# A change to a kernel

A Trainium2 kernel in raw Bass. Each change is traced through the code before it is run; then its result is given, and at the end why.

## The inputs

From the reference program:

~~~python
kernel_name = 'mk_flamingo_gated_d2_seqx_r4_b09ec0'
~~~

The reference program's inputs, by name, type and shape:

~~~text
x: float32 [32, 256, 256]
ctx_1024: float32 [32, 120, 256]
mask_BxS2_bf1: bool [32, 120]
g_xattn: float32 [2]
g_ffn: float32 [2]
L0_xattn_g_x: float32 [256]
L0_xattn_b_x: float32 [256]
L0_xattn_g_l: float32 [256]
L0_xattn_b_l: float32 [256]
L0_xattn_w_q: float32 [256, 512]
L0_xattn_w_kv: float32 [256, 1024]
L0_xattn_w_out: float32 [512, 256]
L0_xattn_g_o: float32 [256]
L0_xattn_b_o: float32 [256]
L0_ffn_Wr: float32 [256, 8]
L0_ffn_br: float32 [8]
L0_ffn_W1: float32 [8, 256, 1024]
L0_ffn_b1: float32 [8, 1024]
L0_ffn_W2: float32 [8, 1024, 256]
L0_ffn_b2: float32 [8, 256]
L1_xattn_Wq: float32 [256, 256]
L1_xattn_bq: float32 [256]
L1_xattn_Wk: float32 [256, 256]
L1_xattn_bk: float32 [256]
L1_xattn_Wv: float32 [256, 256]
L1_xattn_bv: float32 [256]
L1_xattn_Wo: float32 [256, 256]
L1_xattn_bo: float32 [256]
L1_ffn_Wr: float32 [256, 8]
L1_ffn_router_bias: float32 [8]
L1_ffn_Wg: float32 [4, 256, 128]
L1_ffn_Wu: float32 [4, 256, 128]
L1_ffn_Wd: float32 [4, 128, 256]
L1_ffn_conv_w: float32 [4, 1, 256]
L1_ffn_conv_b: float32 [256]
~~~

## The kernel

This version passes the check below. Parts that the changes do not touch are left out, as marked.

~~~python
from contextlib import ExitStack
import numpy as np
import concourse.bass as bass
from concourse import mybir
F32 = mybir.dt.float32
F32R = mybir.dt.float32r
BF16 = mybir.dt.bfloat16
U8 = mybir.dt.uint8
U16 = mybir.dt.uint16
U32 = mybir.dt.uint32
ALU = mybir.AluOpType
ACT = mybir.ActivationFunctionType
# ... lines 13 to 38 left out
def batches(eng, step, tail=1):
# ... lines 40 to 62 left out
def attend(nc, t, keep):
    ctx = ExitStack()
    with ctx:
# ... lines 66 to 123 left out
        stats2 = sb("a_stats2", [P, QT, 6])
        mv2 = sb("a_mv2", [P, QT, 2])
        var2 = sb("a_var2", [P, QT])
        nm2 = sb("a_nm2", [P, QT])
        rs2 = sb("a_rs2", [P, QT])
        sh2 = sb("a_sh2", [P, QT])
        x2h = sb("a_x2h", [P, 2, QT, D])
        rT = sb("a_rT", [P, KD, S])
        lg = sb("a_lg", [P, QT, E0])
        lmax = sb("a_lmax", [P, QT])
        le = sb("a_le", [P, QT, E0])
        lsum = sb("a_lsum", [P, QT])
        pr = sb("a_pr", [P, QT, E0])
        top = sb("a_top", [P, QT, E0])
        topi = sb("a_topi", [P, QT, E0], U32)
        topf = sb("a_topf", [P, QT, 2])
        oh = sb("a_oh", [P, QT, 2, E0])
        ohs = sb("a_ohs", [P, QT, E0], BF16)
        at_e = sb("a_at_e", [P, QT, 2, E0])
        pos = sb("a_pos", [P, QT, 2])
        at_b = sb("a_at_b", [P, QT, 2, E0])
        base = sb("a_base", [P, QT, 2])
        kept = sb("a_kept", [P, QT, 2])
        slot = sb("a_slot", [P, QT, 2])
        slot_s = sb("a_slot_s", [P, QT, 2])
        wsel = sb("a_wsel", [P, QT, 2])
        sidx = sb("a_sidx", [P, 2, QT * 2], U32)
        score = [pb(f"a_score{i}", [P, 512]) for i in range(3)]
        turned = pb("a_turned", [P, 2, 512])
        work = [pb(f"a_work{i}", [P, 512]) for i in range(2)]
        values = pb("a_values", [P, 512])
        SCORE_AT = ((0, 1), (2, 0), (1, 2), (0, 1), (2, 0), (1, 2), (0, 1), (0, 2))
        LOGITS_U, COUNTS_U = 1, 4
        logit_at = score[SCORE_AT[LOGITS_U][0]][:, 3 * P:3 * P + QT * E0]
        count_at = score[SCORE_AT[COUNTS_U][0]][:, 3 * P:3 * P + QT * E0]
        w_in = [sem(f"a_w_in{i}") for i in range(3)]
        first_in, small_in = sem("a_first_in"), sem("a_small_in")
        w_high, w_low = sem("a_w_high"), sem("a_w_low")
        const_ok = sem("a_const_ok")
        const_g = sem("a_const_g")
        waited = sem("a_waited")
        gate_ok = sem("a_gate_ok")
        zero_ok = sem("a_zero_ok")
        zeroed = sem("a_zeroed")
        xn_in = [sem(f"a_xn_in{i}") for i in range(2)]
        cn_in = [sem(f"a_cn_in{i}") for i in range(2)]
        xr_in = [sem(f"a_xr_in{i}") for i in range(2)]
        stats_ok, mv_ok, var_ok, rs_ok, xh_ok = (sem("a_" + s) for s in
                                                 ("stats_ok", "mv_ok", "var_ok", "rs_ok", "xh_ok"))
        xT_ok, cT_ok, kvx_ok, kvc_ok = (sem("a_" + s) for s in ("xT_ok", "cT_ok", "kvx_ok", "kvc_ok"))
        kvin_high, kvin_low = sem("a_kvin_high"), sem("a_kvin_low")
        proj_ok, proj_high, proj_low = (sem("a_" + s) for s in ("proj_ok", "proj_high", "proj_low"))
        mrow_ok, score_a, score_b, nmax_ok = (sem("a_" + s) for s in ("mrow_ok", "score_a", "score_b", "nmax_ok"))
        exp_ok, rden_ok, norm_ok = (sem("a_" + s) for s in ("exp_ok", "rden_ok", "norm_ok"))
        turned_ok, prob_high, prob_low = (sem("a_" + s) for s in ("turned_ok", "prob_high", "prob_low"))
        ctxv_ok, att_high, att_low = (sem("a_" + s) for s in ("ctxv_ok", "att_high", "att_low"))
        out_ok, stats1_ok, mv1_ok, var1_ok, rs1_ok = (sem("a_" + s) for s in
                                                      ("out_ok", "stats1_ok", "mv1_ok", "var1_ok", "rs1_ok"))
        y1_ok, xb_ok, x1_ok = (sem("a_" + s) for s in ("y1_ok", "xb_ok", "x1_ok"))
        x1_out = [sem(f"a_x1_out{i}") for i in range(2)]
        stats2_ok, mv2_ok, var2_ok, rs2_ok, x2h_ok = (sem("a_" + s) for s in
                                                      ("stats2_ok", "mv2_ok", "var2_ok", "rs2_ok", "x2h_ok"))
        rT_ok, rT_out, logit_ok, count_ok = (sem("a_" + s) for s in ("rT_ok", "rT_out", "logit_ok", "count_ok"))
        soft, le_ok, route = (sem("a_" + s) for s in ("soft", "le_ok", "route"))
        sent = keep["sent"]
        N_SOFT = 14
# ... lines 190 to 196 stand in the diff
        def projection(p, u, plane):
            kind, i = UNITS[u]
            bank = work[BANK[u]]
            if kind == "q":
                return bank[:].rearrange("p (m s) -> p m s", m=2), qT[:, p, plane, 2 * i:2 * i + 2], DH ** -0.5
            if kind == "k":
                return bank[:, 0:NKV], kT[:, p, plane, i], 1.0
            rows = C if i == 2 else P
            return (bank[0:rows].rearrange("p (m v d) -> p m v d", m=KI, v=2),
                    vo[0:rows, p, plane, i, :, 0:3:2], 1.0)
        def turned_at(a):
            return turned[:, a, 0:3 * P].rearrange("p (j q) -> p j q", j=3)
        def prob_at(m, i, plane, a):
            return prob2[:, m % 2, plane, a, :, i * P:(i + 1) * P]
        def known(b, lo, hi):
            return not isinstance(b, int) or lo <= b < hi
        ctx.callback(zero_semaphores, nc, sems)
        block = ctx.enter_context(nc.Block())
        def all_steps(eng, step):
            step(0, 0)
            step(1, 1)
            with eng.Fori(1, B // 2 - 1) as pair:
                step(pair * 2, 0)
                step(pair * 2 + 1, 1)
            for b in range(B - 2, B + 2):
                step(b, b % 2)
        def flags(b):
            return known(b, 0, B), known(b, 0, B - 1), known(b, 0, B - 2), known(b, 1, B + 1), known(b, 2, B + 2)
        @block.sync
        def _(eng):
            def load(b, p):
                at_least(eng, xh_ok, 3 * (b - 1))
                eng.dma_start(xn[:, p], t["x"][bass.ds(b, 1)].rearrange("o (k p) d -> p (o k) d", p=P)) \
                    .then_inc(xn_in[p], 16)
                eng.dma_start(cn[0:C, p], t["ctx"][bass.ds(b, 1)].rearrange("o c d -> c (o d)")) \
                    .then_inc(cn_in[p], 16)
            load(0, 0)
            eng.dma_start(ident[:], t["ident"]).then_inc(first_in, 16)
            for i, name in enumerate(("g_l", "b_l", "g_x", "b_x")):
                eng.dma_start(aff[:, i], t[name]).then_inc(first_in, 16)
            eng.dma_start(stage_q, t["w_q"].rearrange("(k p) n -> p k n", p=P)).then_inc(w_in[0], 16)
            eng.dma_start(stage_kv[:], t["w_kv"].rearrange("(k p) n -> p k n", p=P)).then_inc(w_in[1], 16)
            load(1, 1)
            small = [(tri[:].bitcast(U16), t["tri"]),
                     (firstrow[:].bitcast(U16), t["firstrow"]), (iota_e[:], t["iota_e"]), (slot0[:], t["slot0"]),
                     (mask_u8[:], t["mask"].partition_broadcast(P)),
                     (go[:], t["g_o"].partition_broadcast(P)), (bo[:], t["b_o"].partition_broadcast(P)),
                     (br[:], t["br"].partition_broadcast(P)),
                     (gate[:, 0:2], t["g_xattn"].partition_broadcast(P)),
                     (gate[:, 2:4], t["g_ffn"].partition_broadcast(P)),
                     (wr[:], t["Wr0"].rearrange("(k p) n -> p k n", p=P))]
            assert len(small) == N_SMALL
            for dst, src in small:
                eng.dma_start(dst, src).then_inc(small_in, 16)
            eng.dma_start(stage_o, t["w_out"].rearrange("(k p) n -> p k n", p=P)).then_inc(w_in[2], 16)
            eng.wait_ge(w_low, 2)
            for n in range(KD):
                eng.dma_start(stage_kv[:, n], t["W1"][0, n * P:(n + 1) * P]).then_inc(keep["w1_loaded"], 16)
            eng.wait_ge(zero_ok, 1)
            rows = P * 10
            with eng.Fori(0, E0 * SLOTS // rows) as n:
                eng.dma_start(t["slots"][bass.ts(n, rows)].rearrange("(p r t) d -> p r (t d)", p=P, t=2),
                              zeros.unsqueeze(1).to_broadcast([P, 5, 2 * D])) \
                    .then_inc(zeroed, 16)
            def step(b, p):
                at_least(eng, x1_ok, QT * (b - 1))
# ... lines 263 to 273 left out
            store(B - 1, 1)
            for p in range(2):
                eng.wait_ge(x1_out[p], 16 * (B // 2))
        @block.gpsimd
        def _(eng):
            nc.gpsimd.memset(zeros, 0.0).then_inc(zero_ok, 1)
            nc.gpsimd.memset(minus_half[:], -0.5).then_inc(const_g, 1)
            nc.gpsimd.memset(var[:], 1.0).then_inc(const_g, 1)
            nc.gpsimd.memset(nm[:], 0.0).then_inc(const_g, 1)
            eng.wait_ge(const_g, 3)
            def rsqrt(b, mean_var, mean_var_ok, n, v, v_ok, r, r_ok, scales, minus_mean=None, shift=None):
                per = len(scales) * (1 if shift is None else 2)
                of_r = 1 if shift is None else 2
                eng.wait_ge(mean_var_ok, n * (b + 1))
                by_itself(eng, waited)
                for lo, hi, rows, mul, add in scales:
                    nc.gpsimd.tensor_scalar(v[0:rows, lo:hi], mean_var[0:rows, lo:hi, 1], mul, add,
                                            ALU.mult, ALU.add).then_inc(v_ok, 1)
                    if shift is not None:
                        nc.gpsimd.tensor_scalar(minus_mean[0:rows, lo:hi], mean_var[0:rows, lo:hi, 0], -1.0, 0.0,
                                                ALU.mult, ALU.add).then_inc(v_ok, 1)
                eng.wait_ge(v_ok, per * (b + 1))
                nc.gpsimd.tensor_tensor(r[:], v[:], minus_half[:, 0:v.shape[1]], ALU.pow).then_inc(r_ok, 1)
                if shift is not None:
                    eng.wait_ge(r_ok, of_r * b + 1)
                    nc.gpsimd.tensor_tensor(shift[:], minus_mean[:], r[:], ALU.mult).then_inc(r_ok, 1)
            def norm0(b):
                at_least(eng, xh_ok, 3 * b)
                rsqrt(b, mv, mv_ok, 3, var, var_ok, rs, rs_ok,
                      ((0, 2, P, 1.0 + EPS, EPS * EPS), (2, 3, C, 1.0, EPS)), nm, sh)
            def normalise(b, u):
                eng.wait_ge(rden_ok, NG * b + u + 1)
                nc.gpsimd.tensor_tensor(prob[:, u % 2], prob[:, u % 2],
                                        rden[:, u % 2].unsqueeze(2).to_broadcast([P, 2, NKV]), ALU.mult) \
                    .then_inc(norm_ok, 1)
            def residual(b, p):
                eng.wait_ge(xr_in[p], 16 * (b // 2 + 1))
                at_least(eng, x1_ok, QT * b)
                nc.gpsimd.tensor_tensor(xb[:], xr[:, p], bo[:].unsqueeze(1).to_broadcast([P, QT, D]),
                                        ALU.add).then_inc(xb_ok, 1)
            def norm1(b):
                at_least(eng, x1_ok, QT * b)
                rsqrt(b, mv1, mv1_ok, QT, var1, var1_ok, rs1, rs1_ok, ((0, QT, P, 1.0, EPS),))
            def norm2(b):
                at_least(eng, x2h_ok, QT * b)
                rsqrt(b, mv2, mv2_ok, QT, var2, var2_ok, rs2, rs2_ok, ((0, QT, P, 1.0, EPS),), nm2, sh2)
            def dispatch(b, p, n):
                if n == 0:
                    eng.wait_ge(route, N_ROUTE * (b + 1))
                    eng.wait_ge(x2h_ok, QT * (b + 1))
                    by_itself(eng, waited)
                nc.gpsimd.indirect_dma_start(
                    out=t["slots"], out_offset=bass.IndirectOffsetOnAxis(ap=sidx[:, p, n:n + 1], axis=0),
                    in_=x2h[:, p, n // 2], in_offset=None, bounds_check=E0 * SLOTS - 1,
                    oob_is_err=False).then_inc(sent[p], 16)
            norm0(0)
            norm0(1)
            eng.wait_ge(zeroed, 16 * (E0 * SLOTS // (P * 10)))
            eng.wait_ge(const_ok, N_CONST)
            def step(b, p):
                has_b, has_n, has_t, has_r, has_s = flags(b)
                n, q, r, s = b + 1, 1 - p, b - 1, b - 2
                for u in range(NG):
                    if u == 0 and has_r:
                        normalise(r, NG - 1)
                    if u > 0 and has_b:
# ... lines 340 to 350 stand in the diff
                    if u == 7 and has_s:
                        for k in (1, 2, 3):
                            dispatch(s, p, k)
            all_steps(eng, step)
            for p in range(2):
                eng.wait_ge(sent[p], 16 * 2 * QT * (B // 2))
        @block.scalar
        def _(eng):
            eng.wait_ge(w_in[0], 16)
            nc.scalar.activation(wq[:, 0], stage_q, ACT.Copy).then_inc(w_high, 1)
            eng.wait_ge(w_in[1], 16)
            nc.scalar.activation(wkv[:, 0], stage_kv[:], ACT.Copy).then_inc(w_high, 1)
            eng.wait_ge(first_in, 16 * N_FIRST)
            def standardise(b, p):
                eng.wait_ge(rs_ok, 2 * (b + 1))
                at_least(eng, xT_ok, b)
                at_least(eng, cT_ok, b)
                for k in range(QT):
                    nc.scalar.activation(xh[:, k], xn[:, p, k], ACT.Identity, scale=rs[:, k:k + 1],
                                         bias=sh[:, k:k + 1]).then_inc(xh_ok, 1)
                nc.scalar.activation(xh[0:C, 2], cn[0:C, p], ACT.Identity, scale=rs[0:C, 2:3],
                                     bias=sh[0:C, 2:3]).then_inc(xh_ok, 1)
            def affine_x(b):
                eng.wait_ge(xT_ok, b + 1)
                at_least(eng, kvin_low, 2 * b - 1)
                for k in range(KD):
                    nc.scalar.activation(kvin[:, k, C:NKV], work[0][:, k * S:(k + 1) * S], ACT.Identity,
                                         bias=aff[:, 1, k:k + 1], scale=aff[:, 0, k:k + 1]).then_inc(kvx_ok, 1)
            def affine_c(b):
                eng.wait_ge(cT_ok, b + 1)
                at_least(eng, kvin_low, 2 * b)
                for k in range(KD):
                    nc.scalar.activation(kvin[:, k, 0:C], values[:, k * C:(k + 1) * C], ACT.Identity,
                                         bias=aff[:, 3, k:k + 1], scale=aff[:, 2, k:k + 1]).then_inc(kvc_ok, 1)
            def kvin_higher(b, p, part):
                lo, hi, made = ((C, NKV, kvx_ok), (0, C, kvc_ok))[part]
                eng.wait_ge(made, KD * (b + 1))
                at_least(eng, proj_ok, NU * (b - 1))
                nc.scalar.activation(kvin2[:, p, 0, :, lo:hi], kvin[:, :, lo:hi], ACT.Copy).then_inc(kvin_high, 1)
            def high(b, p, u):
                eng.wait_ge(proj_ok, NU * b + u + 1)
                src, dst, scale = projection(p, u, 0)
                if u in (unit("k", 0), unit("q", 1)):
                    at_least(eng, score_a, NG * (b - 1))
                    at_least(eng, score_b, NG * (b - 1))
                if u == unit("v", 2):
                    at_least(eng, ctxv_ok, KI * (b - 1))
                nc.scalar.activation(dst, src, ACT.Copy, scale=scale).then_inc(proj_high, 1)
            def exps(b, u):
                at_least(eng, turned_ok, 2 * (NG * b + u - 1))
                for a in range(2):
                    eng.wait_ge(nmax_ok, 2 * (NG * b + u) + a + 1)
                    nc.scalar.activation(prob[:, u % 2, a], score[SCORE_AT[u][a]][:, 0:NKV], ACT.Exp,
                                         bias=nmax[:, u % 2, a:a + 1],
                                         accum_out=den[:, u % 2, a:a + 1]).then_inc(exp_ok, 1)
            def turned_high(b, u):
                m, i = u // 2, u % 2
                if i == 0:
                    at_least(eng, ctxv_ok, KI * b + m - 1)
                for a in range(2):
                    eng.wait_ge(turned_ok, 2 * (NG * b + u) + a + 1)
                    nc.scalar.activation(prob_at(m, i, 0, a), turned_at(a), ACT.Copy).then_inc(prob_high, 1)
            def att_higher(b, m):
                eng.wait_ge(ctxv_ok, KI * b + m + 1)
                at_least(eng, out_ok, b)
                nc.scalar.activation(att2[:, 0, m], values[:, 0:S], ACT.Copy).then_inc(att_high, 1)
# ... lines 417 to 448 left out
            def step(b, p):
                has_b, has_n, has_t, has_r, has_s = flags(b)
                n, q, r, s = b + 1, 1 - p, b - 1, b - 2
                for u in range(NG):
                    if u == 0 and has_b:
# ... lines 454 to 456 left out
                    if u == 1 and has_r:
                        att_higher(r, 2)
                    if u == 2 and has_n:
# ... lines 460 to 462 left out
                    if u == 3 and has_r:
                        att_higher(r, 3)
                    if u == 5 and has_b:
                        att_higher(b, 0)
                    if u == 6 and has_n:
                        high(n, q, unit("q", 1))
                    if u == 7 and has_t:
                        affine_x(b + 2)
                    if u == 7 and has_b:
                        att_higher(b, 1)
                    if u < 2:
                        if has_r:
                            turned_high(r, NG - 2 + u)
                    elif has_b:
                        turned_high(b, u - 2)
                    if u == 0 and has_b:
                        high(b, p, unit("v", 2))
                    if u == 1 and has_b:
                        high(b, p, unit("v", 0))
                    if u == 2 and has_b:
                        high(b, p, unit("v", 1))
                    if has_n and u in (4, 5, 6):
                        high(n, q, unit("k", u - 4))
                    if u == 7 and has_n:
                        high(n, q, unit("q", 0))
                    if has_b:
                        exps(b, u)
                    if u == 0 and has_n:
                        kvin_higher(n, q, 0)
                    if u == 2 and has_n:
                        kvin_higher(n, q, 1)
                    if u == 5 and has_t:
                        standardise(b + 2, p)
                    if u == 6 and has_r:
# ... lines 497 to 499 left out
        def _(eng):
# ... lines 501 to 516 left out
            def lower(b, p, u):
                eng.wait_ge(proj_high, NU * b + u + 1)
                src, dst, scale = projection(p, u, 1)
                high = projection(p, u, 0)[1].bitcast(F32)
                if scale == 1.0:
                    low = nc.vector.tensor_tensor(dst, src, high, ALU.subtract)
                else:
                    low = nc.vector.scalar_tensor_tensor(dst, src, scale, high, ALU.mult, ALU.subtract)
                low.then_inc(proj_low, 1)
# ... lines 526 to 530 left out
            def row_max(b, u):
                for a, done in ((0, score_a), (1, score_b)):
                    eng.wait_ge(done, NG * b + u + 1)
                    nc.vector.tensor_reduce(nmax[:, u % 2, a:a + 1], score[SCORE_AT[u][a]][:, 0:NKV], AX.X,
                                            ALU.max, negate=True).then_inc(nmax_ok, 1)
            def over_sum(b, u):
                eng.wait_ge(exp_ok, 2 * (NG * b + u + 1))
                nc.vector.reciprocal(rden[:, u % 2], den[:, u % 2]).then_inc(rden_ok, 1)
# ... lines 539 to 617 left out
                assert step == N_SOFT
            def counts_in(b):
                eng.wait_ge(soft, N_SOFT * (b + 1))
                eng.wait_ge(count_ok, b + 1)
                if known(b, 0, B - 2):
                    eng.wait_ge(score_a, NG * (b + 2) + COUNTS_U + 1)
                counts = count_at.rearrange("p (t e) -> p t e", t=QT)
                nc.vector.tensor_tensor(at_e[:], oh[:], counts.unsqueeze(2).to_broadcast([P, QT, 2, E0]),
                                        ALU.mult).then_inc(route, 1)
            def place(b, p):
                step = 1
                def then(*instructions):
                    nonlocal step
                    step += len(instructions)
                    for instruction in instructions:
                        instruction.then_inc(route, 1)
                    eng.wait_ge(route, N_ROUTE * b + step)
                at_least(eng, sent[p], 16 * 2 * QT * (b // 2))
                first_row = slot0[:, bass.ds(b, 1)].rearrange("p o e -> p (o e)")
                then(nc.vector.tensor_tensor(at_b[:].rearrange("p t k e -> p (t k) e"),
                                             oh[:].rearrange("p t k e -> p (t k) e"),
                                             first_row.unsqueeze(1).to_broadcast([P, QT * 2, E0]), ALU.mult))
                then(nc.vector.reduce_sum(pos[:], at_e[:], AX.X),
                     nc.vector.reduce_sum(base[:], at_b[:], AX.X))
                then(nc.vector.tensor_scalar(kept[:], pos[:], float(CAP), None, ALU.is_lt),
                     nc.vector.scalar_tensor_tensor(slot[:], pos[:], float(CAP - 1), base[:], ALU.min, ALU.add))
                then(nc.vector.tensor_scalar(slot_s[:], kept[:], -float(NOWHERE), float(NOWHERE), ALU.mult, ALU.add),
                     nc.vector.tensor_tensor(wsel[:], top[:, :, 0:2], kept[:], ALU.mult))
                then(nc.vector.tensor_tensor(sidx[:, p], slot[:].rearrange("p t k -> p (t k)"),
                                             slot_s[:].rearrange("p t k -> p (t k)"), ALU.add),
                     nc.vector.tensor_scalar(keep["weight"][:, bass.ds(b, 1)].rearrange("p o n -> p (o n)"),
                                             wsel[:].rearrange("p t k -> p (t k)"), tgate[:, 2:3], None, ALU.mult),
                     nc.vector.tensor_copy(keep["row"][:, bass.ds(b, 1)].rearrange("p o n -> p (o n)"),
                                           slot[:].rearrange("p t k -> p (t k)")))
                assert step == N_ROUTE
            stat(0, 0)
            nc.vector.memset(turned[:], 0.0).then_inc(const_ok, 1)
            nc.vector.memset(vo[:, :, :, :, :, 1].bitcast(F32), 0.0).then_inc(const_ok, 1)
            stat(1, 1)
            def weights_lower(n, both, whole):
                eng.wait_ge(w_high, n + 1)
                nc.vector.tensor_tensor(both[:, 1], whole, both[:, 0].bitcast(F32), ALU.subtract) \
                    .then_inc(w_low, 1)
            weights_lower(0, wq, stage_q)
            weights_lower(1, wkv, stage_kv[:])
            kvin_lower(0, 0, 0)
            kvin_lower(0, 0, 1)
            eng.wait_ge(small_in, 16 * N_SMALL)
            mask_line(0, 0)
            for u in range(unit("k", 3)):
                lower(0, 0, u)
            eng.wait_ge(gate_ok, 1)
            nc.vector.tensor_scalar(go[:], go[:], tgate[:, 0:1], None, ALU.mult).then_inc(const_ok, 1)
            nc.vector.tensor_scalar(bo[:], bo[:], tgate[:, 0:1], None, ALU.mult).then_inc(const_ok, 1)
            nc.vector.tensor_copy(keep["gate"][:], tgate[:]).then_inc(const_ok, 1)
            weights_lower(2, wo, stage_o)
            eng.wait_ge(const_ok, N_CONST)
            def step(b, p):
                has_b, has_n, has_t, has_r, has_s = flags(b)
                n, q, r, s = b + 1, 1 - p, b - 1, b - 2
                for u in range(NG):
                    if u == 0 and has_b:
                        lower(b, p, unit("k", 3))
                    if u == 1 and has_r:
                        att_lower(r, 2)
                    if u == 3 and has_r:
# ... lines 684 to 696 stand in the diff
                            turned_low(r, NG - 2 + u)
                    elif has_b:
                        turned_low(b, u - 2)
                    if u == LOGITS_U and has_s:
                        logits_in(s)
                    if u == COUNTS_U and has_s:
# ... lines 703 to 721 stand in the diff
                        kvin_lower(n, q, 0)
                    if u == 2 and has_s:
                        choose(s)
                    if u == 3 and has_n:
                        kvin_lower(n, q, 1)
                    if u == 3 and has_t:
                        stat(b + 2, p)
                    if u == 5 and has_r:
                        out_norm(r, q)
                        x1_stat(r, q)
                    if u == 6 and has_s:
                        place(s, p)
                    if u == 6 and has_n:
                        mask_line(n, q)
            all_steps(eng, step)
        @block.tensor
        def _(eng):
            def turn_x(b):
                eng.wait_ge(xh_ok, 3 * (b + 1))
                at_least(eng, proj_low, NU * (b - 1) + unit("k", 2) + 1)
                for k in range(KD):
                    for i in range(QT):
                        last = nc.tensor.transpose(work[0][:, k * S + i * P:k * S + (i + 1) * P],
                                                   xh[:, i, k * P:(k + 1) * P], ident[:])
                last.then_inc(xT_ok, 1)
            def turn_c(b):
                eng.wait_ge(xh_ok, 3 * (b + 1))
                at_least(eng, kvc_ok, KD * b)
                at_least(eng, att_low, KI * (b - 2) + 3)
                for k in range(KD):
                    last = nc.tensor.transpose(values[:, k * C:(k + 1) * C],
                                               xh[0:C, 2, k * P:(k + 1) * P], ident[0:C, 0:C])
                last.then_inc(cT_ok, 1)
            def project(b, p, u):
                kind, i = UNITS[u]
                if u == unit("k", 0):
                    eng.wait_ge(kvin_low, 2 * (b + 1))
                    at_least(eng, proj_low, NU * b)
                elif u == unit("q", 1):
                    at_least(eng, y1_ok, QT * (b - 1))
                    if isinstance(b, int) and b == 1:
                        eng.wait_ge(proj_low, unit("v", 2) + 1)
                elif u == unit("k", 2):
                    eng.wait_ge(proj_low, NU * b + unit("k", 1) + 1)
                elif u == unit("q", 0):
                    eng.wait_ge(proj_low, NU * b + unit("q", 1) + 1)
                elif u == unit("k", 3):
                    eng.wait_ge(proj_low, NU * b + unit("k", 2) + 1)
                    if not (isinstance(b, int) and b >= B - 1):
                        eng.wait_ge(kvx_ok, KD * (b + 2))
                elif u == unit("v", 2):
                    eng.wait_ge(proj_low, NU * b + unit("q", 0) + 1)
# ... lines 774 to 780 stand in the diff
                        cols = slice((2 * i + m) * P, (2 * i + m + 1) * P)
                        last = split_product(nc, out[:, m * S:(m + 1) * S], lambda a, k: wq[:, a, k, cols],
                                             lambda a, k: kvin2[:, p, a, k, C:NKV], KD)
                elif kind == "k":
                    cols = slice(i * P, (i + 1) * P)
                    last = split_product(nc, out[:, 0:NKV], lambda a, k: wkv[:, a, k, cols],
                                         lambda a, k: kvin2[:, p, a, k, :], KD)
                else:
                    lo, hi = ((C, C + P), (C + P, NKV), (0, C))[i]
                    last = split_product(nc, out[0:hi - lo, :], lambda a, k: kvin2[:, p, a, k, lo:hi],
                                         lambda a, k: wkv[:, a, k, INNER:], KD)
                last.then_inc(proj_ok, 1)
            def scores(b, p, u):
                m, i = u // 2, u % 2
                at_least(eng, exp_ok, 2 * (NG * b + u - 1) + 1)
                if u == 0:
                    eng.wait_ge(mrow_ok, b + 1)
                if i == 0:
                    eng.wait_ge(proj_low, NU * b + (unit("q", 0) if m < 2 else unit("k", m)) + 1)
                for w, (plane_q, plane_k) in enumerate(PASSES):
                    for a in range(2):
                        rows = slice(64 * a, 64 * a + 64)
                        nc.tensor.matmul(score[SCORE_AT[u][a]][:, 0:NKV], qT[rows, p, plane_q, m, i * P:(i + 1) * P],
                                         kT[rows, p, plane_k, m], start=w == 0, stop=False)
                for a, done in ((0, score_a), (1, score_b)):
                    rows = slice(64 * a, 64 * a + 64)
                    nc.tensor.matmul(score[SCORE_AT[u][a]][:, 0:C], firstrow[rows], mask_row[rows, p],
                                     start=False, stop=True).then_inc(done, 1)
            def turn_prob(b, u):
                eng.wait_ge(norm_ok, NG * b + u + 1)
                for a in range(2):
                    at_least(eng, prob_low, 2 * (NG * b + u - 1) + a + 1)
                    for j, lo, hi in ((0, C, C + P), (1, C + P, NKV), (2, 0, C)):
                        last = nc.tensor.transpose(turned[0:hi - lo, a, j * P:(j + 1) * P],
                                                   prob[:, u % 2, a, lo:hi], ident[:])
                    last.then_inc(turned_ok, 1)
            def times_v(b, p, m):
                eng.wait_ge(prob_low, 2 * (NG * b + 2 * m + 2))
                if m == 0:
                    eng.wait_ge(proj_low, NU * (b + 1))
                    at_least(eng, att_low, KI * b)
                    if not (isinstance(b, int) and b >= B - 1):
                        eng.wait_ge(kvc_ok, KD * (b + 2))
                elif m == 1:
                    eng.wait_ge(att_low, KI * b + 1)
                elif m == 2:
                    at_least(eng, rT_out, b)
                    eng.wait_ge(att_low, KI * b + 2)
                else:
                    eng.wait_ge(att_low, KI * b + 3)
                    if not (isinstance(b, int) and b >= B - 2):
                        eng.wait_ge(kvc_ok, KD * (b + 3))
                out = values[:, 0:S]
                todo = [(a, v, w, j) for a in range(2) for j in range(3) for v, w in PASSES]
                for n, (a, v, w, j) in enumerate(todo):
                    rows = P if j < 2 else C
                    last = nc.tensor.matmul(
                        out, vo[0:rows, p, v, j, m].rearrange("p c d -> p (c d)")[:, a * DH:a * DH + P],
                        prob2[0:rows, m % 2, w, a, j], start=n == 0, stop=n == len(todo) - 1)
                last.then_inc(ctxv_ok, 1)
            def output(b):
# ... lines 842 to 848 stand in the diff
                            eng.wait_ge(att_low, KI * b + k + 1)
                        last = split_product(nc, work[1][:, i * D:(i + 1) * D],
                                             lambda a, _: att2[:, a, k, i * P:(i + 1) * P],
                                             lambda a, _: wo[:, a, k], 1, start=k == 0, stop=k == KI - 1)
                last.then_inc(out_ok, 1)
            def router_turn(b, p, bank_free):
                eng.wait_ge(x2h_ok, QT * (b + 1))
                eng.wait_ge(att_low, KI * (b + 1) + (2 if bank_free else 0))
                for k in range(KD):
                    for i in range(QT):
                        last = nc.tensor.transpose(values[:, k * S + i * P:k * S + (i + 1) * P],
                                                   x2h[:, p, i, k * P:(k + 1) * P], ident[:])
                last.then_inc(rT_ok, 1)
            def router_logits(b):
                eng.wait_ge(rT_out, b + 1)
                eng.wait_ge(exp_ok, 2 * (NG * (b + 2) + LOGITS_U) - 1 if known(b, 0, B - 2) else 2 * NG * B)
                for i in range(QT):
                    for k in range(KD):
                        last = nc.tensor.matmul(logit_at[:, i * E0:(i + 1) * E0], rT[:, k, i * P:(i + 1) * P],
                                                wr[:, k], start=k == 0, stop=k == KD - 1)
                last.then_inc(logit_ok, 1)
            def router_count(b):
                eng.wait_ge(soft, N_SOFT * (b + 1))
                eng.wait_ge(exp_ok, 2 * (NG * (b + 2) + COUNTS_U) - 1 if known(b, 0, B - 2) else 2 * NG * B)
                for i in range(QT):
                    for k in range(i + 1):
                        last = nc.tensor.matmul(count_at[:, i * E0:(i + 1) * E0], tri[:, 0 if k == i else 1],
                                                ohs[:, k], start=k == 0, stop=k == i)
                last.then_inc(count_ok, 1)
            eng.wait_ge(first_in, 16 * N_FIRST)
            turn_x(0)
            turn_c(0)
            eng.wait_ge(w_low, 2)
            for kind, i in (("k", 0), ("k", 1), ("q", 1), ("k", 2)):
                project(0, 0, unit(kind, i))
            turn_x(1)
            project(0, 0, unit("q", 0))
            project(0, 0, unit("k", 3))
            eng.wait_ge(small_in, 16 * N_SMALL)
            eng.wait_ge(const_ok, N_CONST)
            def step(b, p):
                has_b, has_n, has_t, has_r, has_s = flags(b)
                n, q, r, s = b + 1, 1 - p, b - 1, b - 2
                for u in range(NG):
                    if u < 2:
                        if has_r:
                            turn_prob(r, NG - 2 + u)
                    elif has_b:
                        turn_prob(b, u - 2)
                    if u == 0 and has_b:
                        project(b, p, unit("v", 2))
                    if u == 1 and has_b:
                        project(b, p, unit("v", 0))
                    if u == 2 and has_b:
# ... lines 903 to 908 stand in the diff
                        router_logits(s)
                    if u == COUNTS_U and has_s:
                        router_count(s)
                    if has_b:
                        scores(b, p, u)
                    if u == 0 and has_r:
                        times_v(r, q, 2)
                    if u == 1 and has_n:
                        turn_c(n)
                    if u == 2 and has_r:
                        times_v(r, q, 3)
                    if u == 3 and has_r:
                        output(r)
                    if u == 4 and has_b:
                        times_v(b, p, 0)
                    if u == 5 and has_n:
# ... lines 925 to 932 stand in the diff
                        router_turn(r, q, has_b)
            all_steps(eng, step)
N_FIRST = 5
N_SMALL = 11
N_CONST = 5
CH = 2 * P
NC = SLOTS // CH
PIECES = 4
LATE = (("WqT", KD * D), ("WkT", KD * D), ("WvT", KD * D), ("WoT", KD * D),
        ("Wg", EM * KD * P), ("Wu", EM * KD * P), ("Wd", EM * D), ("Wr1", KD * E1))
LATE_AT = {name: sum(size for _, size in LATE[:n]) for n, (name, _) in enumerate(LATE)}
LATE_SIZE = sum(size for _, size in LATE)
def experts(nc, t, keep):
    ctx = ExitStack()
    with ctx:
        def sb(name, shape, dt=F32):
            return ctx.enter_context(nc.sbuf_tensor(name, shape, dt))
        def pb(name, shape):
            return ctx.enter_context(nc.psum_tensor(name, shape, F32))
        sems = []
        def sem(name):
            sems.append(ctx.enter_context(nc.semaphore(name)))
            return sems[-1]
        w1_in = keep["w1_in"]
        w2_in = sb("e_w2_in", [P, KH, D])
        w1 = sb("e_w1", [P, 2, 2, KD, HID], F32R)
        w2 = sb("e_w2", [P, 2, 2, KH, D], F32R)
        b1 = sb("e_b1", [P, KH, E0])
        b2 = sb("e_b2", [P, E0, D])
        ident = sb("e_ident", [P, P])
        rows = sb("e_rows", [P, 2, 2, D])
        rowsT = sb("e_rowsT", [P, 2, 2, KD, CH], F32R)
        hidden = sb("e_hidden", [P, KH, CH])
        hidden2 = sb("e_hidden2", [P, 2, 2, KH, CH], F32R)
        y = sb("e_y", [P, 2, 2, D])
        turned = pb("e_turned", [P, KD * CH])
        first = pb("e_first", [P, 4, 512])
        second = [pb(f"e_second{i}", [P, 2, D]) for i in range(2)]
        ident_in, small_in = sem("e_ident_in"), sem("e_small_in")
        w_in = [sem(f"e_w_in{i}") for i in range(PIECES)]
        waited = sem("e_waited")
        w_high, w_low = sem("e_w_high"), sem("e_w_low")
        rows_in = [sem(f"e_rows_in{i}") for i in range(2)]
        turned_ok, rows_high, rows_low = sem("e_turned_ok"), sem("e_rows_high"), sem("e_rows_low")
        first_ok, relu_ok, hid_high, hid_low = (sem("e_" + s) for s in
                                                ("first_ok", "relu_ok", "hid_high", "hid_low"))
        second_ok, y_ok = sem("e_second_ok"), sem("e_y_ok")
        y_out = [sem(f"e_y_out{i}") for i in range(2)]
        late_w = sb("e_late_w", [P, LATE_SIZE])
        late = keep["late"]
        late_in, late_high, late_low = keep["late_in"], keep["late_high"], keep["late_low"]
        def late_piece(n):
            cols = slice(n * LATE_SIZE // PIECES, (n + 1) * LATE_SIZE // PIECES)
            return late_w[:, cols], late[:, 0, cols], late[:, 1, cols]
        def piece(p, n, plane):
            if n < 2:
                return w1_in[:, n], w1[:, p, plane, n]
            half = slice((n - 2) * KH // 2, (n - 1) * KH // 2)
            return w2_in[:, half], w2[:, p, plane, half]
        def rounds(eng, step):
            def pair(e0, last):
                for p in range(2):
                    for c in range(NC):
                        step((e0 + p) * NC + c, e0 + p, p, c, (p * NC + c) % 2,
                             NC * (1 - p) + NC - 1 - c if last else NC)
            pair(0, False)
# ... lines 999 to 1004 left out
        def _(eng):
# ... lines 1006 to 1027 left out
            for name, size in LATE:
# ... lines 1029 to 1032 left out
                elif name == "Wd":
# ... lines 1034 to 1050 left out
        def _(eng):
# ... lines 1052 to 1080 left out
            def step(g, e, p, c, q, left):
# ... lines 1082 to 1088 left out
                elif c < PIECES:
# ... lines 1090 to 1093 left out
        def _(eng):
# ... lines 1095 to 1124 left out
            def step(g, e, p, c, q, left):
# ... lines 1126 to 1132 left out
                elif c < PIECES:
# ... lines 1134 to 1182 left out
def finish(nc, t, keep):
    ctx = ExitStack()
    with ctx:
# ... lines 1186 to 1346 left out
        def _(eng):
# ... lines 1348 to 1379 left out
            def lower(b, high_ok, done, dst, src, high, low_ok, count=1):
                eng.wait_ge(high_ok, count)
                if done is not None:
                    at_least(eng, *done)
                nc.gpsimd.tensor_tensor(dst, src, high.bitcast(F32), ALU.subtract).then_inc(low_ok, 1)
            def cx_lower(b):
                lower(b, cx_high, (a_ok, b), cx[:, 1], cf[:], cx[:, 0], cx_low, b + 1)
            def hid_lower(b, j):
                es = slice(2 * j, 2 * j + 2)
                lower(b, hid_high, (down_ok, 2 * b), hid2[:, 1, es], hid[:, es], hid2[:, 0, es], hid_low,
# ... lines 1390 to 2052 left out
~~~

## The check

Each version is built for the chip and then run in the instruction-level simulator with its race detector on. The run must end, and the outputs must be finite and agree with the reference within bounds. A version can fail by a data race, a semaphore race, a deadlock, NaN or inf, wrong values, a read of memory that it has not written, or a refusal by the build. The simulator fills memory that was never written with NaN and refuses most reads of bytes that still belong to an earlier tile. The race detector takes semaphore waits and drains, with what follows from them, as order. Queue order serves between TensorE's matmuls and transposes, except in the row-tile case below; on another engine it does not order a compute instruction's write after an earlier compute instruction's read, whatever the distance. It also counts as data races, when nothing orders them, two engines on one PSUM bank and 32-partition quadrant, reads included; two matmuls from different row tiles of one tiling mode into one bank and quadrant; and two Pool instructions in which different Q7 cores both read or both write the same 16 partitions, the cores being counted from each operand's start partition. A wait on an engine's compute instruction covers its earlier compute instructions. Most reads of SBUF or PSUM bytes last written under another tensor's name are refused, padding included.

## Change 1, to the kernel above

~~~diff
--- before.py
+++ after.py
@@ -190,7 +190,7 @@
         N_ROUTE = 11
         NG = 2 * KI
         UNITS = (("k", 0), ("k", 1), ("q", 1), ("k", 2), ("q", 0), ("k", 3), ("v", 2), ("v", 0), ("v", 1))
-        BANK = (0, 0, 1, 0, 1, 0, 1, 0, 0)
+        BANK = (0, 0, 1, 0, 1, 0, 1, 0, 1)
         NU = len(UNITS)
         def unit(kind, i):
             return UNITS.index((kind, i))
@@ -340,11 +340,11 @@
                         normalise(b, u - 1)
                     if u == 3 and has_r:
                         residual(r, q)
-                    if u == 3 and has_t:
+                    if u == 4 and has_t:
                         norm0(b + 2)
                     if u == 4 and has_r:
                         norm1(r)
-                    if u == 5 and has_r:
+                    if u == 6 and has_r:
                         norm2(r)
                     if u == 6 and has_s:
                         dispatch(s, p, 0)
@@ -684,13 +684,15 @@
                         att_lower(r, 3)
                     if u == 5 and has_b:
                         att_lower(b, 0)
+                    if u == 6 and has_b:
+                        over_sum(b, u - 1)
                     if u == 6 and has_n:
                         lower(n, q, unit("q", 1))
                     if u == 7 and has_b:
                         att_lower(b, 1)
                     if u == 0 and has_r:
                         over_sum(r, NG - 1)
-                    if u > 0 and has_b:
+                    if u > 0 and u != 6 and has_b:
                         over_sum(b, u - 1)
                     if u < 2:
                         if has_r:
@@ -703,19 +705,19 @@
                         counts_in(s)
                     if u == 7 and has_n:
                         lower(n, q, unit("q", 0))
+                    if has_b:
+                        row_max(b, u)
                     if u == 0 and has_b:
                         lower(b, p, unit("v", 2))
                     if u == 1 and has_b:
                         lower(b, p, unit("v", 0))
                     if u == 2 and has_b:
                         lower(b, p, unit("v", 1))
-                    if has_n and u in (4, 5, 6):
-                        lower(n, q, unit("k", u - 4))
-                    if has_b:
-                        row_max(b, u)
                     if u == 4 and has_r:
                         out_stat(r)
                         out_centre(r)
+                    if has_n and u in (4, 5, 6):
+                        lower(n, q, unit("k", u - 4))
                     if u == 1 and has_s:
                         logits_shift(s)
                     if u == 1 and has_n:
@@ -774,7 +776,7 @@
                 elif u == unit("v", 0):
                     eng.wait_ge(proj_low, NU * b + unit("k", 3) + 1)
                 else:
-                    eng.wait_ge(proj_low, NU * b + u)
+                    eng.wait_ge(proj_low, NU * b + unit("v", 2) + 1)
                 out = work[BANK[u]]
                 if kind == "q":
                     for m in range(2):
@@ -842,7 +844,7 @@
                 if isinstance(b, int) and b == 0:
                     eng.wait_ge(w_low, 3)
                 if not (isinstance(b, int) and b >= B - 1):
-                    eng.wait_ge(proj_low, NU * (b + 1) + unit("v", 2) + 1)
+                    eng.wait_ge(proj_low, NU * (b + 2))
                 for i in range(QT):
                     for k in range(KI):
                         if i == 0:
@@ -903,6 +905,8 @@
                         project(b, p, unit("v", 1))
                     if has_n and u in (4, 5, 6):
                         project(n, q, unit("k", u - 4))
+                    if u == 7 and has_t:
+                        turn_x(b + 2)
                     if u == 7 and has_n:
                         project(n, q, unit("q", 0))
                     if u == LOGITS_U and has_s:
@@ -925,8 +929,6 @@
                         project(n, q, unit("q", 1))
                     if u == 6 and has_b:
                         times_v(b, p, 1)
-                    if u == 6 and has_t:
-                        turn_x(b + 2)
                     if u == 7 and has_n:
                         project(n, q, unit("k", 3))
                     if u == 7 and has_r:
~~~

### Trace

1. The diff, hunk by hunk.
- `BANK`: unit 8 (v1) moves from `work[0]` to `work[1]`.
- Pool: `norm0(b + 2)` moves from u=3 to u=4 and `norm2(r)` from u=5 to u=6 (`mv`, `rs`, `mv2`, `rs2`, `sh2`).
- Vector: at u=6 `over_sum` is issued ahead of `lower(n, q, unit("q", 1))`, and the old position excludes u=6 (`den`, `rden`, `rden_ok`).
- Vector: `row_max` goes ahead of the v lowers. The k lowers go behind `out_stat` and `out_centre` (`nmax_ok`, `proj_low`).
- `project`, the `else` branch: the wait on `proj_low` goes from `NU * b + u` to `NU * b + unit("v", 2) + 1`.
- `output`: the `proj_low` wait goes from `NU * (b + 1) + unit("v", 2) + 1` to `NU * (b + 2)`.
- Tensor: `turn_x(b + 2)` moves from u=6 to u=7, ahead of `project(n, q, unit("q", 0))` (`work[0]`, `xT_ok`).

2. Numbers. `UNITS` gives k0=0, k1=1, q1=2, k2=3, q0=4, k3=5, v2=6, v0=7, v1=8, and NU=9. After the change `work[0]` holds k0, k1, k2, k3, v0 and the x transposes. `work[1]` holds q1, q0, v2, v1 and the output product.

3. Is v1 in `work[1]` safe behind v2? Its predecessor there is v2, read by `high` on ScalarE and then by `lower` on VectorE. `lower` waits for `proj_high`, so `proj_low >= 9b + 7` means that both reads are done. The new wait is exactly 9b + 7, and it fits v1.

4. Who writes `work[1]` after v1? `output(r)` at u=3 of step b, with r = b-1, waits for 9(r+2) = 9(b+1), so all nine units of b are lowered. At r = B-1 the wait is skipped. There the `att_low` waits stand in: `att_lower(B-1, 0)` is issued at u=5 of step B-1, after `lower` of v1 at u=2 on the same engine, and a wait on an engine's compute instruction covers its earlier compute instructions.

5. The first q1 is the odd case. `project(1, 1, unit("q", 1))` runs at u=5 of step 0, and its special wait is only `unit("v", 2) + 1` = 7, which does not cover v1. However, k0 of b=1 is projected at u=4 under `at_least(eng, proj_low, NU * b)` = 9. TensorE has therefore already waited for all units of b=0. That closes it.

6. Which units reach the `else` branch? The chain names k0, q1, k2, q0, k3, v2 and, in the hunk's context, v0. The hunk starts at line 774 with the v0 test, directly after the printed v2 wait, so no other branch is hidden. Two units are left over: k1 (1) and v1 (8). The old expression `NU * b + u` served both: 9b + 1 for k1 (k0 lowered) and 9b + 8 for v1. The new constant is 9b + 7 for both.

7. Follow k1 at b=0. TensorE's prologue runs `for kind, i in (("k", 0), ("k", 1), ("q", 1), ("k", 2))`.
- `project(0, 0, 0)` waits for `kvin_low >= 2`, and its proj_low threshold is 0. Its last matmul brings `proj_ok` to 1.
- `project(0, 0, 1)` now waits for `proj_low >= 7`.
- ScalarE: `high(0, 0, 0)` waits for `proj_ok >= 1` and gives `proj_high` = 1. `high` of unit 1 waits for `proj_ok >= 2`.
- VectorE: `for u in range(unit("k", 3)): lower(0, 0, u)`. u=0 waits for `proj_high >= 1` and gives `proj_low` = 1. u=1 waits for `proj_high >= 2`.
`proj_ok` reaches 2 only through the projection that TensorE is holding back.

8. Could `proj_low` rise by another route? The printed increment is `low.then_inc(proj_low, 1)` in `lower`, which always first waits for `proj_high >= 9b + u + 1`. `proj_high` is incremented in `high`, after `proj_ok >= 9b + u + 1`. ScalarE's prologue is partly left out, but `high` for unit 1 cannot pass its own wait wherever it stands. Even the whole VectorE prologue, units 0 to 4, would yield only 5. The value stays at 1 against 7, so TensorE, ScalarE and VectorE all stop. Sync and Pool end up behind them.

9. Would a race or a bad read be met before this point? Up to it only the unchanged prologue runs: loads, norms, `turn_x(0)`, `turn_c(0)` and k0. None of the moved blocks has been entered, and the only changed wait met is the k1 one. An earlier report has no source in the diff.

10. The remaining moves, briefly, as if k1 passed.
- `row_max(b, 0)` before `lower` of v2: `scores(b, 0)` needs `proj_low` only to 9b + 5, so there is no cycle. At u=2 v1 needs 9b + 7, given at u=0.
- `out_stat(r)` before `lower(n, q, 0)` at u=4: `output(r)` needs `att_lower(r, 3)` and the v1 lower, both issued earlier on VectorE.
- `turn_x(b + 2)` at u=7 waits for 9(b+1) + 4, which is k2 lowered at u=6. `project` of k3 then waits for `kvx_ok` from `affine_x(b + 2)` at u=7 on ScalarE, which follows `xT_ok`.
- `norm0(b + 2)` at u=4 follows `stat(b + 2, p)` at u=3 and precedes `standardise` at u=5.
- `norm2(r)` at u=6 follows `x1_stat` at u=5. `over_sum(b, 5)` needs only `exp_ok` of u=5.
None of these adds a second fault on the printed lines.

11. Weighing. The widened `else` wait is right for v1 and impossible for k1: k1 of a batch must wait for seven lowers of that same batch, its own among them. It is hit on every schedule, in the first projections. The forecast is a hang on `proj_low` with TensorE stopped at k1 of batch 0.

Verdict before the run: it deadlocks (chance of passing: 2 in 100).

### Result

The version deadlocked.

~~~text
DeadlockException: Deadlock detected!
simulate(): machine quiescent with 49 timeline(s) still parked — deadlock:
  core 0 I-1796: parked on SemWait { wait: SyncWait { sync_type: semaphore, id: 139, ant_name: Some("a_proj_high"), wait_mode: sem_ge_imm, wait_value: Some(2), wait_reg: None }, receive_overhead_ns: 7 }
  core 0 I-214: parked on SemWait { wait: SyncWait { sync_type: semaphore, id: 115, ant_name: Some("a_const_ok"), wait_mode: sem_ge_imm, wait_value: Some(5), wait_reg: None }, receive_overhead_ns: 8 }
  core 0 I-3373: parked on SemWait { wait: SyncWait { sync_type: semaphore, id: 140, ant_name: Some("a_proj_low"), wait_mode: sem_ge_imm, wait_value: Some(7), wait_reg: None }, receive_overhead_ns: 29 }
[cut]
~~~

## Trying a fix

Steps 6 to 8 found this fault. I-3373 waits for a_proj_low >= 7, the first k1 projection's new threshold; I-1796 waits for a_proj_high >= 2, which needs that projection. I-214 waits for a_const_ok >= 5. k1 must regain 9b + 1; v1 can keep 9b + 7.

~~~diff
--- before.py
+++ after.py
@@ -776,4 +776,6 @@
                 elif u == unit("v", 0):
                     eng.wait_ge(proj_low, NU * b + unit("k", 3) + 1)
+                elif u == unit("k", 1):
+                    eng.wait_ge(proj_low, NU * b + unit("k", 0) + 1)
                 else:
                     eng.wait_ge(proj_low, NU * b + unit("v", 2) + 1)
~~~

k1 follows k0 in work[0], and proj_low >= 9b + 1 proves both reads of k0 done without asking for k1's own lowering. Only v1 now reaches the last branch, where 9b + 7 releases work[1] after v2. The moved turn_x, norms, row_max and k lowers now run for the first time; their printed waits form no cycle. A left-out wait or a bank race behind them remains the risk, and it looks small. Chance of passing: 90 in 100.

The patched version passed the check.

The pass confirms that k1's own branch removes the hang and that v1 can keep 9b + 7 in `work[1]`; the patched version was not run on a chip. The patch cures the fault, adds no order beyond k1's former 9b + 1 and gives up no part of the change. The moved blocks passed together, and no hunk is proven alone. The special wait of 7 for batch 1's q1 does not cover v1; k0's wait for 9 does, so raising it is optional.

## Why change 1 failed

The rule comes from the code: a wait must not need increments that follow from the waiting instruction itself. Before the change, `NU * b + u` asked only for the units ahead of `u`, so it suited both k1 and v1. The Trainium skill's "Debugging Trainium Hangs" names unsatisfiable semaphore waits as a cause of hangs, so a chip would hang too (not run).

The trace in hindsight. Steps 6 to 8 decided it, and they hold: the units that reach the `else`, then the threshold that batch 0 cannot meet. The first result settles that the hang comes first, as step 9 said. Step 8 leaned on a partly left-out ScalarE prologue, but the wait inside `high` carries it. The failing run stopped too early to test steps 5 and 10. The patched version ran past that point with those lines unchanged, so its pass agrees with both, q1 of batch 1 behind k0's 9 included. Step 10 relied in part on left-out bodies such as `out_stat`, and the pass bears on its moves only together.

To carry over. When a wait in a fall-through branch is retuned for one unit, list every unit that reaches the branch and check that each can meet the new value, on its first trip and on every later one, without increments that depend on its own work.
